# A change to a kernel

A Trainium2 kernel in raw Bass. Each change is traced through the code before it is run; then its result is given, and at the end why.

## The inputs

From the reference program:

~~~python
kernel_name = 'mk_adj_preln_d2_adj_r2_b007f1'
~~~

The reference program's inputs, by name, type and shape:

~~~text
x: float32 [64, 128, 128]
adj: float32 [128, 128]
L0_gnn_Wg0: float32 [128, 128]
L0_gnn_bg0: float32 [128]
L0_gnn_Wg1: float32 [128, 128]
L0_gnn_bg1: float32 [128]
L0_gnn_Wih: float32 [4, 512, 128]
L0_gnn_Whh: float32 [4, 512, 128]
L0_gnn_bih: float32 [4, 512]
L0_gnn_bhh: float32 [4, 512]
L1_gnn_W: float32 [3, 128, 128]
L1_gnn_bias: float32 [128]
~~~

## The kernel

This version passes the check below. Parts that the changes do not touch are left out, as marked.

~~~python
from collections import namedtuple
from contextlib import ExitStack
import concourse.bass as bass
from concourse import mybir
F32 = mybir.dt.float32
F32R = mybir.dt.float32r
ALU = mybir.AluOpType
ACT = mybir.ActivationFunctionType
B, T, D = 64, 128, 128
G = 16
GROUPS = B // G
HB = G // 2
STREAMS = 2
PACK = 512 // T
QUARTERS = 4
HBANKS = HB // PACK
EPS = 1e-5
PARTS = 3
SIDES = 2
QUADS = G // PACK
HALF = PACK // 2
END_PIECES = ((0, 2), (2, 3), (3, 4))
I, F, C, O = range(4)
FIRST_STEP = (I, C, O)
LATER_STEP = (I, C, F, O)
F_READ = LATER_STEP.index(F) + 1
SKIPS = (1, 2, 3, 4)
def lstm_units():
    units = []
    for p in SKIPS:
        chunks = max(1, (T // p) * HB // 512)
        nw = (T // p) // chunks
        for c in range(chunks):
            for j in range(p):
                for s in range(STREAMS):
                    units.append((p, s, j, c * nw, nw, FIRST_STEP if j == 0 else LATER_STEP))
    return units
UNITS = lstm_units()
GATES_BEFORE = [sum(len(u[5]) for u in UNITS[:k]) for k in range(len(UNITS) + 1)]
GATES = GATES_BEFORE[-1]
def ends_last_skip(k):
    p, s, j = UNITS[k][:3]
    return p == SKIPS[-1] and j == p - 1
STEPS_OF = [2 if u[5] == FIRST_STEP else 3 if ends_last_skip(k) else 4 for k, u in enumerate(UNITS)]
STEPS_BEFORE = [sum(STEPS_OF[:k]) for k in range(len(UNITS) + 1)]
STEPS = STEPS_BEFORE[-1]
def last_unit(k, s):
    return next((n for n in range(k - 1, -1, -1) if UNITS[n][1] == s), None)
LAST_OF = [last_unit(len(UNITS), s) for s in range(STREAMS)]
LOWS = len(UNITS) - STREAMS
WARM = 16
TURN, VALUE, SUM, FORGET = "turn", "value", "sum", "forget"
Piece = namedtuple("Piece", ["what", "n", "s", "after"])
Plan = namedtuple("Plan", [
    "at",
    "f_after",
    "quads",
    "between",
    "mid",
    "late",
])
FILL = {4: 6, 9: 6}
LOW, OWN, ADD = "low", "own", "add"
LAST = QUADS - 1
ON_SCALAR = QUADS // 2
START = {(1, 3): (Piece(SUM, -1, 0, None),),
         (2, 2): (Piece(VALUE, 0, 1, None),), (3, 0): (Piece(VALUE, 1, 0, (SUM, -1)),),
         (3, 2): (Piece(VALUE, 2, 1, (VALUE, 0)),), (4, 0): (Piece(VALUE, 3, 0, (VALUE, 1)),),
         (4, 3): (Piece(SUM, 0, 0, (VALUE, 3)),),
         (5, 1): (Piece(VALUE, 4, 1, (VALUE, 2)),), (6, 1): (Piece(VALUE, 5, 1, (VALUE, 4)),),
         (6, 3): (Piece(VALUE, 6, 1, (VALUE, 5)),), (7, 3): (Piece(VALUE, 7, 0, (FORGET, 6)),),
         (8, 0): (Piece(VALUE, 8, 0, (VALUE, 7)),), (8, 3): (Piece(SUM, 1, 1, (FORGET, 7)),),
         (9, 3): (Piece(VALUE, 9, 0, (VALUE, 8)),), (10, 3): (Piece(VALUE, 10, 1, (SUM, 1)),),
         (11, 3): (Piece(VALUE, 11, 0, (FORGET, 10)),), (14, 3): (Piece(SUM, 2, 1, (FORGET, 13)),)}
TURN_AT = {(1, 1): 0, (4, 1): 1, (6, 0): 2, (10, 0): 3}
START_F = {6: (SUM, 0), 7: (VALUE, 6), 10: (VALUE, 9), 11: (VALUE, 10), 12: (VALUE, 11)}
START_BETWEEN = {0: ((LOW, 0),), 1: ((ADD, -1),), 14: ((ADD, 2),)}
START_MID = {0: ((OWN, -1),), 4: ((LOW, 1),), 5: ((ADD, 0),), 7: ((OWN, 1),), 9: ((ADD, 1),), 12: ((OWN, 2),)}
START_LATE = {4: ((OWN, 0),), 5: ((LOW, 2),), 9: ((LOW, 3),)}
STEADY = Plan(
    at={**START, (12, 3): (Piece(VALUE, 12, 1, (FORGET, 11)),), (13, 3): (Piece(VALUE, 13, 0, (FORGET, 12)),),
        (15, 1): (Piece(VALUE, 14, 0, (VALUE, 13)),), (16, 3): (Piece(VALUE, 15, 1, (SUM, 2)),)},
    f_after={**START_F, 13: (VALUE, 12), 16: (VALUE, 14), 17: (VALUE, 15)},
    quads=QUADS, between=START_BETWEEN, mid=START_MID, late=START_LATE)
LATE = Plan(at=START, f_after={**START_F, 17: (SUM, 2)}, quads=LAST,
            between=START_BETWEEN, mid=START_MID, late=START_LATE)
PLANS = (None,) + (GROUPS - 2) * (STEADY,) + (LATE,)
def on_pool(g, q):
    return g == GROUPS - 1 and q < ON_SCALAR
def shifts_to(q):
    return q + 1 - ON_SCALAR
def present(g, n):
    return g > 0 or n >= 0
POOL_SKIPS = 3
LATE_HIGH_AT = {6: ("wi",), 7: ("wh",), 16: ("wl",)}
LATE_LOW_AT = {7: ("wi",), 9: ("wh",), 18: ("wl",)}
LATE_ORDER = ("wi", "wh", "wl")
CELL_EARLY = (1, 2, 15)
FIRST_CELL_EARLY = (1, 2, 3, 15)
IN_HALVES = (7, 13)
LN_STATS_AT = {3: range(0, 3), 5: range(3, 5), 6: range(5, 9), 10: range(9, 12), 11: range(12, G)}
LN_COMBINE_AT = 11
LN_APPLY_AT = {12: (0, 1), 16: (2, 3, 4), 17: (5, 6, 7), 18: (8, 9, 10), 19: (11, 12, 13), 20: (14, 15)}
FIRST_STATS_AT = {4: range(0, 3), 5: range(3, 6), 6: range(6, 8), 8: (8,), 9: (9,), 10: (10,), 11: range(11, 14),
                  12: range(14, G)}
FIRST_COMBINE_AT = {6: 0, 14: 1}
FIRST_APPLY_AT = {7: (0, 1), 8: (2, 3), 9: (4, 5), 10: (6, 7), 16: (8, 9), 17: (10, 11), 18: (12, 13), 19: (14, 15)}
FIRST_RELU_AT = {12: 0, 20: 1}
FIRST_U_AT = 15
LN_RELU_AT = {18: 0, 20: 1}
def program(nc, x_tbd, x_dbt, adj_t, adj_diag, wg0, bg0_col, wg1, bg1, wih_t, whh_t, bih_t, bhh_t, w_l1, bias, bias_row, out_tbd):
    with ExitStack() as ctx:
        def sb(name, shape, dt=F32):
            return ctx.enter_context(nc.sbuf_tensor(name, shape, dt))
        def sem(name):
            return ctx.enter_context(nc.semaphore(name))
        X = sb("X", [T, B, D])
        H0 = sb("H0", [T, G, D])
        H3 = sb("H3", [T, G, D])
        HTH = sb("HTH", [128, 2, PACK * T], F32R)
        HTL = sb("HTL", [128, 2, PACK * T], F32R)
        U = sb("U", [128, STREAMS, HB * T])
        Z = sb("Z", [128, STREAMS, HB * T])
        Y = sb("Y", [T, STREAMS, HB * D])
        HH = sb("HH", [128, STREAMS, T, HB], F32R)
        HL = sb("HL", [128, STREAMS, T, HB], F32R)
        HF = sb("HF", [128, STREAMS, HB // 2, T, 2])
        SH = sb("SH", [128, STREAMS, 512], F32R)
        SL = sb("SL", [128, STREAMS, 512], F32R)
        GT = sb("GT", [128, STREAMS, 4, 512])
        CS = sb("CS", [128, STREAMS, 512])
        IC = sb("IC", [128, STREAMS, 512])
        TC = sb("TC", [128, STREAMS, 512])
        HT = sb("HT", [128, STREAMS, 512])
        WI = sb("WI", [D, 4, 4 * D])
        WH = sb("WH", [D, 3, 4 * D])
        WIH = sb("WIH", [D, 4, 4 * D], F32R)
        WIL = sb("WIL", [D, 4, 4 * D], F32R)
        WHH = sb("WHH", [D, 3, 4 * D], F32R)
        WHL = sb("WHL", [D, 3, 4 * D], F32R)
        ADJ = sb("ADJ", [T, T])
        ADJ2 = sb("ADJ2", [T, SIDES, T])
        DIAG = sb("DIAG", [T, 1])
        WG0 = sb("WG0", [D, D])
        WG1 = sb("WG1", [D, D])
        WL1 = sb("WL1", [D, PARTS, D])
        WLH = sb("WLH", [D, PARTS, D], F32R)
        WLL = sb("WLL", [D, PARTS, D], F32R)
        BG0 = sb("BG0", [D, 1])
        BG0T = sb("BG0T", [D, T])
        BG1 = sb("BG1", [T, D])
        BIAS = sb("BIAS", [T, D])
        BI = sb("BI", [D, 16])
        BH = sb("BH", [D, 16])
        BG = sb("BG", [D, 16])
        ONES = sb("ONES", [T, D])
        IDENT = sb("IDENT", [128, 128])
        ST1 = sb("ST1", [T, G, 6])
        MINUS1 = sb("MINUS1", [T, G])
        SHIFT1 = sb("SHIFT1", [T, G])
        VE1 = sb("VE1", [T, G])
        RS1 = sb("RS1", [T, G])
        ST2 = sb("ST2", [T, G, 6])
        MINUS2 = sb("MINUS2", [T, G])
        LN = sb("LN", [T, 5, G])
        VE2 = sb("VE2", [T, G])
        RS2 = sb("RS2", [T, G])
        NHALF = sb("NHALF", [T, G])
        PS = ctx.enter_context(nc.psum_tensor("PS", [128, 8, 512], F32))
        MEANS = nc.dram_tensor("means", (GROUPS - 1, STREAMS, HB * T), F32, kind="Internal").ap()
        x_first = sem("x_first")
        x_quarter = [sem(f"x_quarter{q}") for q in range(QUARTERS)]
        x_rest = sem("x_rest")
        w_adj = sem("w_adj")
        w_gcn = sem("w_gcn")
        w_ih = sem("w_ih")
        w_hh = sem("w_hh")
        late_high = sem("late_high")
        late_low = sem("late_low")
        w_late = sem("w_late")
        consts = sem("consts")
        split_w = sem("split_w")
        bias_ready = sem("bias_ready")
        rowsum_mm = sem("rowsum_mm")
        bn1 = sem("bn1")
        ln_step = sem("ln_step")
        var1 = sem("var1")
        rs1 = sem("rs1")
        shift1 = sem("shift1")
        norm1 = sem("norm1")
        h0_first = sem("h0_first")
        h0_ready = sem("h0_ready")
        u_mm = sem("u_mm")
        u_sb = sem("u_sb")
        u_first = sem("u_first")
        z_mm = sem("z_mm")
        z_sb = sem("z_sb")
        h1_ready = sem("h1_ready")
        y_mm = sem("y_mm")
        y_sb = sem("y_sb")
        out_ready = sem("out_ready")
        v_mm = sem("v_mm")
        h_high = sem("h_high")
        h_low = sem("h_low")
        gate_mm = sem("gate_mm")
        gate_act = sem("gate_act")
        lstm_step = sem("lstm_step")
        half_cell = sem("half_cell")
        half_tanh = sem("half_tanh")
        half_high = sem("half_high")
        half_forgot = sem("half_forgot")
        cell_ready = sem("cell_ready")
        tanh_ready = sem("tanh_ready")
        h_out = sem("h_out")
        t_mm = sem("t_mm")
        x2_ready = sem("x2_ready")
        bn2 = sem("bn2")
        var2 = sem("var2")
        rs2 = sem("rs2")
        pool_shifted = sem("pool_shifted")
        centred = sem("centred")
        xt_in = sem("xt_in")
        xt_summed = [sem(f"xt_summed{s}") for s in range(STREAMS)]
        xt_centred = [sem(f"xt_centred{s}") for s in range(STREAMS)]
        means_out = [sem(f"means_out{s}") for s in range(STREAMS)]
        bias_in = sem("bias_in")
        turn_mm = sem("turn_mm")
        turn_high = sem("turn_high")
        turn_low = sem("turn_low")
        value_mm = sem("value_mm")
        value_sb = sem("value_sb")
        own_ready = sem("own_ready")
        shifted_x = sem("shifted_x")
        out_mm = sem("out_mm")
        stored = sem("stored")
        COMBINE = 5
        def bank(s, n):
            return PS[:, 4 * s + n, :]
        def as_batches(ap):
            return ap.rearrange("p (b t) -> p b t", b=PACK)
        def windows(h, s, p, j, w0, nw):
            first = p * w0 + j
            return h[:, s, first:first + p * (nw - 1) + 1:p, :]
        def full_windows(s, p, j, w0, nw):
            first = p * w0 + j
            return HF[:, s, :, first:first + p * (nw - 1) + 1:p, :].rearrange("p c w e -> p w c e")
        def as_pairs(ap):
            return ap.rearrange("p w (c e) -> p w c e", e=2)
        def late_parts(what):
            if what == "wi":
                return WI[:, POOL_SKIPS, :], WIH[:, POOL_SKIPS, :], WIL[:, POOL_SKIPS, :]
            if what == "wh":
                return WH[:, POOL_SKIPS - 1, :], WHH[:, POOL_SKIPS - 1, :], WHL[:, POOL_SKIPS - 1, :]
            return WL1[:, :, :], WLH[:, :, :], WLL[:, :, :]
        def values(q):
            return (WI, WH)[q % 2]
        def quad(q):
            return slice(q * PACK, (q + 1) * PACK)
        def turned_x(q):
            return H3[:, quad(q), :].rearrange("p b t -> p (b t)")
        def turned_stream(s):
            return H3[:, s * HB:(s + 1) * HB, :].rearrange("p b t -> p (b t)")
        def of_batch(h, g, b):
            if g == GROUPS - 1:
                return h[:, b * T:(b + 1) * T]
            return h.rearrange("p (c t e) -> p c t e", c=HALF, e=2)[:, b // 2, :, b % 2]
        def wait_apart(eng, sem, count, met, met_count):
            count = count if isinstance(count, int) else eng.snap(count)
            eng.wait_ge(met, met_count)
            eng.wait_ge(sem, count)
        block = ctx.enter_context(nc.Block())
        @block.sync
        def _(sp):
            sp.dma_start(X[:, 0:HALF, :], x_tbd[:, 0:HALF, :]).then_inc(x_first, 16)
            for q in range(QUARTERS):
                part = slice(HALF if q == 0 else q * G // QUARTERS, (q + 1) * G // QUARTERS)
                sp.dma_start(X[:, part, :], x_tbd[:, part, :]).then_inc(x_quarter[q], 16)
                if q == 0:
                    sp.dma_start(ADJ[:, :], adj_t).then_inc(w_adj, 16)
            sp.dma_start(WG0[:, :], wg0).then_inc(w_gcn, 16)
            sp.dma_start(BG0[:, :], bg0_col).then_inc(w_gcn, 16)
            sp.dma_start(WG1[:, :], wg1).then_inc(w_gcn, 16)
            sp.dma_start(BG1[:, :], bg1.rearrange("(a n) -> a n", a=1).broadcast_to([T, D])).then_inc(w_gcn, 16)
            sp.dma_start(BI[:, :], bih_t).then_inc(w_gcn, 16)
            sp.dma_start(BH[:, :], bhh_t).then_inc(w_gcn, 16)
            sp.dma_start(WI[:, :, :], wih_t).then_inc(w_ih, 16)
            sp.dma_start(WH[:, :, :], whh_t).then_inc(w_hh, 16)
            sp.dma_start(WL1[:, :, :], w_l1).then_inc(w_late, 16)
            sp.dma_start(DIAG[:, :], adj_diag).then_inc(w_late, 16)
            sp.dma_start(BIAS[:, :], bias.rearrange("(a n) -> a n", a=1).broadcast_to([T, D])).then_inc(w_late, 16)
            for g in range(1, GROUPS):
                sp.dma_start(X[:, g * G:(g + 1) * G, :], x_tbd[:, g * G:(g + 1) * G, :]).then_inc(x_rest, 16)
            def load_turned(g):
                if g > 0:
                    sp.wait_ge(turn_low, QUADS * g)
                sp.dma_start(H3[:, :, :].rearrange("p b t -> p (b t)"), x_dbt[:, g, :]).then_inc(xt_in, 16)
            def spread_means(g, s):
                n = STREAMS * g + s
                sp.wait_ge(var2, 2 * n + 1)
                sp.dma_start(MEANS[g, s, :].rearrange("(c t e) -> t c e", c=HB // 2, e=2),
                             MINUS2[:, s * HB:(s + 1) * HB].rearrange("t (c e) -> t c e", e=2)).then_inc(means_out[s], 16)
            def store(i, quads):
                for q in quads:
                    pieces = END_PIECES if i == GROUPS - 1 and q == LAST else ((0, PACK),)
                    for n, (lo, hi) in enumerate(pieces):
                        if on_pool(i, q):
                            sp.wait_ge(pool_shifted, q + 1)
                        elif i == GROUPS - 1:
                            sp.wait_ge(shifted_x, shifts_to(q))
                        else:
                            sp.wait_ge(bias_in, 16 * (i + 1))
                        sp.wait_ge(out_ready, QUADS * i + q + 1 + n)
                        part = slice(i * G + q * PACK + lo, i * G + q * PACK + hi)
                        sp.dma_start(out_tbd[:, part, :], X[:, part, :]).then_inc(stored, 16)
            load_turned(0)
            for i in range(GROUPS - 1):
                for s in range(STREAMS):
                    spread_means(i, s)
                if i > 0:
                    store(i - 1, (LAST,))
                store(i, range(LAST))
                if i < GROUPS - 2:
                    load_turned(i + 1)
            store(GROUPS - 2, (LAST,))
            store(GROUPS - 1, range(QUADS))
            sp.wait_ge(stored, 16 * (GROUPS * QUADS + len(END_PIECES) - 1))
        @block.gpsimd
        def _(pool):
            pool.memset(ONES[:, :], 1.0).then_inc(consts, 1)
            pool.memset(NHALF[:, :], -0.5).then_inc(consts, 1)
            pool.memset(IDENT[:, :], 0.0).then_inc(consts, 1)
            pool.wait_ge(consts, 3)
            pool.affine_select(out=IDENT[:, :], in_=IDENT[:, :], compare_op=ALU.not_equal, fill=1.0,
                               base=0, pattern=[[-1, 128]], channel_multiplier=1).then_inc(consts, 1)
            def rstd(ve, var, count, rs, done, lo, hi):
                pool.wait_ge(var, count)
                pool.tensor_tensor(rs[:, lo:hi], ve[:, lo:hi], NHALF[:, lo:hi], ALU.pow).then_inc(done, 1)
            pool.wait_ge(consts, 2)
            for q in range(QUARTERS):
                part = slice(q * G // QUARTERS, (q + 1) * G // QUARTERS)
                rstd(VE1, var1, 2 * q + 2, RS1, rs1, part.start, part.stop)
                pool.wait_ge(rs1, q + 1)
                pool.tensor_tensor(SHIFT1[:, part], MINUS1[:, part], RS1[:, part], ALU.mult).then_inc(shift1, 1)
            pool.wait_ge(consts, 4)
            pool.wait_ge(w_adj, 16)
            for k, sign in enumerate((1, -1)):
                pool.affine_select(out=ADJ2[:, k, :], in_=ADJ[:, :], compare_op=ALU.is_gt, fill=0.0,
                                   base=0, pattern=[[-sign, T]], channel_multiplier=sign).then_inc(consts, 1)
            pool.wait_ge(w_ih, 16)
            done = 0
            for p in range(POOL_SKIPS):
                pairs = [(WI[:, p, :], WIH[:, p, :], WIL[:, p, :])]
                if p:
                    pool.wait_ge(w_hh, 16)
                    pairs.append((WH[:, p - 1, :], WHH[:, p - 1, :], WHL[:, p - 1, :]))
                for w, high, low in pairs:
                    pool.tensor_copy(high, w).then_inc(split_w, 1)
                    done += 1
                    pool.wait_ge(split_w, done)
                    pool.tensor_tensor(low, w, high.bitcast(F32), ALU.subtract).then_inc(split_w, 1)
                    done += 1
            def group(i):
                if i == 0:
                    for s in range(STREAMS):
                        rstd(VE1, var1, 2 * (QUARTERS + s + 1), RS1, rs1, HB * s, HB * s + HB)
                else:
                    rstd(VE1, var1, 2 * (QUARTERS + i + 2), RS1, rs1, 0, G)
                pool.wait_ge(xt_in, 16 * (i + 1))
                for s in range(STREAMS):
                    pool.wait_ge(lstm_step, STEPS * i + STEPS_BEFORE[LAST_OF[s] + 1])
                    pool.dma_start(turned_stream(s), HF[:, s, :, :, :].rearrange("p c t e -> p (c t e)"),
                                   accum_op=ALU.add).then_inc(xt_summed[s], 16)
                for s in range(STREAMS):
                    pool.wait_ge(xt_summed[s], 16 * (i + 1))
                    pool.wait_ge(means_out[s], 16 * (i + 1))
                    pool.dma_start(turned_stream(s), MEANS[i, s, :].rearrange("(a n) -> a n", a=1).broadcast_to(
                        [128, HB * T]), accum_op=ALU.add).then_inc(xt_centred[s], 16)
                    if i > 0:
                        pool.wait_ge(value_sb, G * (i - 1) + HB * (s + 1))
                    rstd(VE2, var2, 2 * STREAMS * i + 2 * s + 2, RS2, rs2, HB * s, HB * s + HB)
                pool.wait_ge(bn2, G * (i + 1))
                part = slice(i * G, (i + 1) * G)
                pool.dma_start(X[:, part, :].rearrange("t b d -> t (b d)"), bias_row.rearrange("(a n) -> a n", a=1).broadcast_to(
                    [T, G * D]), accum_op=ALU.add).then_inc(bias_in, 16)
            for i in range(GROUPS - 1):
                group(i)
            i = GROUPS - 1
            for q in range(QUADS):
                pool.wait_ge(value_sb, G * (i - 1) + PACK * (q + 1))
                rstd(VE2, var2, 2 * STREAMS * i + 2 * q + 2, RS2, rs2, PACK * q, PACK * q + PACK)
                if on_pool(i, q):
                    pool.wait_ge(w_late, 48)
                    pool.wait_ge(centred, q + 1)
                    part = slice(i * G + q * PACK, i * G + (q + 1) * PACK)
                    pool.tensor_tensor(X[:, part, :], X[:, part, :],
                                       BIAS[:, :].unsqueeze(1).broadcast_to([T, PACK, D]),
                                       ALU.add).then_inc(pool_shifted, 1)
        @block.tensor
        def _(pe):
            def graph_u(s, g, batches=range(HB)):
                first = isinstance(g, int) and g == 0
                if not first:
                    pe.wait_ge(h0_ready, STREAMS * (g - 1) + s + 1)
                for n in batches:
                    if first:
                        pe.wait_ge(h0_first, HB * s + n + 1)
                    ps = bank(n // PACK, F) if g == 1 and s == 0 else bank(s, 2 + n // PACK)
                    mm = pe.matmul(as_batches(ps)[:, n % PACK, :],
                                   H0[:, s * HB + n, :], ADJ[:, :], start=True, stop=True)
                    if n % PACK == PACK - 1:
                        mm.then_inc(u_mm, 1)
            def graph_z(s, g, after_transpose):
                first = isinstance(g, int) and g == 0
                for n in range(HBANKS):
                    if first and s == 0:
                        pe.wait_ge(u_first, n + 1)
                    else:
                        pe.wait_ge(u_sb, 2 * HBANKS * g + (s - 1) * HBANKS + n + 1)
                    if after_transpose:
                        pe.wait_ge(x2_ready, 2 * HBANKS * (g - 1) + s * HBANKS + n + 1)
                    pe.matmul(bank(s, n), WG0[:, :], U[:, s, 512 * n:512 * n + 512],
                              start=True, stop=True).then_inc(z_mm, 1)
            def graph_y(s, g):
                for n in range(HB):
                    if n % PACK == 0:
                        pe.wait_ge(h1_ready, 2 * HBANKS * g + s * HBANKS + n // PACK + 1)
                    mm = pe.matmul(as_batches(bank(s, 2 + n // PACK))[:, n % PACK, :],
                                   Z[:, s, T * n:T * n + T], WG1[:, :], start=True, stop=True)
                    if n % PACK == PACK - 1:
                        mm.then_inc(y_mm, 1)
            def graph_v(s, g):
                for n in range(HB):
                    if n % PACK == 0:
                        pe.wait_ge(y_sb, 2 * HBANKS * g + s * HBANKS + n // PACK + 1)
                    mm = pe.matmul(as_batches(bank(s, n // PACK))[:, n % PACK, :],
                                   Y[:, s, D * n:D * n + D], ADJ[:, :], start=True, stop=True)
                    if n % PACK == PACK - 1:
                        mm.then_inc(v_mm, 1)
            def unit(k, i, plan):
                p, s, j, w0, nw, gates = UNITS[k]
                prev = last_unit(k, s)
                n = nw * HB
                if prev is None:
                    pe.wait_ge(h_high, 2 * HBANKS * i + HBANKS * (s + 1))
                    pe.wait_ge(h_low, 2 * HBANKS * i + HBANKS * s + 1)
# ... lines 446 to 451 left out
                if isinstance(i, int) and i == 0 and k in FILL:
                    for n_fill in range(FILL[k]):
                        pe.matmul(bank(0, F)[:, 0:T], ONES[:, :], ONES[:, :], start=True, stop=True)
                if plan is None and k == FIRST_U_AT:
                    pe.wait_ge(gate_act, GATES * i + GATES_BEFORE[prev] + F_READ)
                    graph_u(0, i + 1)
                for m, q in enumerate(gates):
                    if plan is None and q == F and k in (FIRST_U_AT + 1, FIRST_U_AT + 2):
                        pe.wait_ge(u_sb, 2 * HBANKS * (i + 1) - HBANKS + k - FIRST_U_AT)
                    for piece in plan.at.get((k, m), ()) if plan else ():
                        last_piece(piece, i - 1)
                    if plan and q == F and k in plan.f_after:
                        wait_read(plan.f_after[k], i - 1)
                    if j == 0 and p > 1 and m == 0:
                        if plan is None and prev in IN_HALVES:
                            pe.wait_ge(half_high, IN_HALVES.index(prev) + 1)
                        pe.wait_ge(lstm_step, STEPS * i + STEPS_BEFORE[prev] + STEPS_OF[prev] - (1 if plan is None else 0))
                    if prev is not None:
                        read = UNITS[prev][5].index(q) if q in UNITS[prev][5] else 0
                        pe.wait_ge(gate_act, GATES * i + GATES_BEFORE[prev] + read + 1)
# ... lines 472 to 474 left out
                    pe.matmul(dst, WIL[:, p - 1, cols], x_high, start=False, stop=False)
                    if j == 0 and p > 1 and plan is None:
                        continue
                    if prev is None and m == 0:
                        pe.wait_ge(h_low, 2 * HBANKS * i + HBANKS * (s + 1))
                    if j == 0 and p > 1 and m == 0:
                        pe.wait_ge(h_out, LOWS * i + prev + 1)
                    mm = pe.matmul(dst, WIH[:, p - 1, cols], x_low, start=False, stop=(j == 0))
                    if j == 0:
                        mm.then_inc(gate_mm, 1)
                if j == 0 and p > 1 and plan is None:
                    pe.wait_ge(h_out, LOWS * i + prev + 1)
                    for q in gates:
                        pe.matmul(bank(s, q)[:, 0:n].rearrange("p (w b) -> p w b", b=HB),
                                  WIH[:, p - 1, q * D:q * D + D], x_low, start=False, stop=True).then_inc(gate_mm, 1)
                if j > 0:
                    pe.wait_ge(lstm_step, STEPS * i + STEPS_BEFORE[prev] + STEPS_OF[prev])
                    for q in gates:
# ... lines 493 to 501 left out
                        pe.matmul(dst, WHH[:, p - 2, cols], SL[:, s, 0:n], start=False,
                                  stop=True).then_inc(gate_mm, 1)
                for piece in plan.at.get((k, len(gates)), ()) if plan else ():
                    last_piece(piece, i - 1)
            def transpose_h(s, i, batches=range(HB)):
                pe.wait_ge(lstm_step, STEPS * i + STEPS_BEFORE[LAST_OF[s] + 1])
                for n in batches:
                    mm = pe.transpose(as_batches(bank(s, n // PACK))[:, n % PACK, :],
                                      HF[:, s, n // 2, :, n % 2], IDENT[:, :])
                    if n % PACK == PACK - 1:
                        mm.then_inc(t_mm, 1)
            def last_turn(g, q, ps):
                pe.wait_ge(centred, q + 1)
                for n in range(PACK):
                    mm = pe.transpose(as_batches(ps)[:, n, :], H3[:, q * PACK + n, :], IDENT[:, :])
                mm.then_inc(turn_mm, 1)
            def last_value(g, n, ps):
                q, b = divmod(n, PACK)
                if b == 0:
                    pe.wait_ge(turn_low, QUADS * g + q + 1)
                dst = ps[:, 0:PARTS * D]
                high, low = (of_batch(h[:, q % 2, :], g, b) for h in (HTH, HTL))
                w_high, w_low = (w[:, :, :].rearrange("p k e -> p (k e)") for w in (WLH, WLL))
                pe.matmul(dst, high, w_high, start=True, stop=False)
                pe.matmul(dst, high, w_low, start=False, stop=False)
                pe.matmul(dst, low, w_high, start=False, stop=True).then_inc(value_mm, 1)
            def last_side(g, q, k, ps, lo=0, hi=PACK):
                if k == 0:
                    pe.wait_ge(value_sb, G * g + q * PACK + hi)
                mm = pe.matmul(ps[:, lo * D:hi * D], ADJ2[:, k, :], values(q)[:, 1 + k, lo * D:hi * D],
                               start=(k == 0), stop=(k == SIDES - 1))
                if k == SIDES - 1 and (hi == PACK or (g == GROUPS - 1 and q == LAST)):
                    mm.then_inc(out_mm, 1)
            def last_sum(g, q, ps, lo=0, hi=PACK):
                for k in range(SIDES):
                    last_side(g, q, k, ps, lo, hi)
            def wait_read(after, g):
                what, n = after
                if what == TURN:
                    pe.wait_ge(turn_low, QUADS * g + n + 1)
                elif what == VALUE:
                    pe.wait_ge(value_sb, G * g + n + 1)
                elif what == SUM:
                    pe.wait_ge(out_ready, QUADS * g + n + 1)
                else:
                    pe.wait_ge(gate_act, GATES * g + GATES + GATES_BEFORE[n] + F_READ)
            def last_piece(piece, g):
                what, n, s, after = piece
                if not present(g, n):
                    return
                if after and present(g, after[1]):
                    wait_read(after, g)
                if what == VALUE:
                    last_value(g, n, bank(s, F))
                else:
                    last_sum(g, n, bank(s, F))
# ... lines 558 to 573 left out
            def units(i, plan):
                for k in range(len(UNITS)):
                    unit(k, i, plan)
            def next_graph(i):
# ... lines 578 to 588 left out
                for s in range(STREAMS):
                    graph_v(s, i + 1)
            units(0, None)
            pe.wait_ge(consts, 4)
            next_graph(0)
# ... lines 594 to 599 left out
            i = GROUPS - 1
            units(i, LATE)
            transpose_h(0, i, range(PACK, HB))
            last_value(i - 1, 12, bank(0, 2))
# ... lines 604 to 607 left out
            transpose_h(1, i)
            wait_read((VALUE, 12), i - 1)
            last_side(i - 1, LAST, 0, bank(0, 2), 0, HALF)
            def tail_turn(q):
                if q < 2:
                    pe.wait_ge(x2_ready, 2 * HBANKS * i + q + 1)
                else:
                    wait_read((TURN, q - 2), i)
                last_turn(i, q, bank(0, q % 2))
            def tail_values(q):
                for n in range(q * PACK, q * PACK + PACK):
                    if n < 3:
                        wait_read((VALUE, 13 + n), i - 1)
                    else:
                        wait_read((VALUE, n - 3), i)
                    last_value(i, n, (bank(0, 3), bank(1, 2), bank(1, 3))[n % 3])
            def tail_sum(q):
                if q < 2:
                    pe.wait_ge(x2_ready, 2 * HBANKS * i + HBANKS + q + 1)
                else:
                    wait_read((SUM, q - 2), i)
                last_sum(i, q, bank(1, q % 2), 0, HALF)
                last_sum(i, q, bank(1, q % 2), HALF, PACK)
            tail_turn(0)
            last_side(i - 1, LAST, 1, bank(0, 2), 0, HALF)
            last_sum(i - 1, LAST, bank(0, 2), HALF, PACK)
            tail_values(0)
            tail_turn(1)
# ... lines 636 to 642 left out
            tail_values(3)
            wait_read((SUM, 1), i)
            last_sum(i, LAST, bank(1, 1), *END_PIECES[0])
            wait_read((SUM, -1), i)
            last_sum(i, LAST, bank(0, 2), *END_PIECES[1])
            wait_read((TURN, 2), i)
            last_sum(i, LAST, bank(0, 0), *END_PIECES[2])
        @block.scalar
        def _(act):
            def relu_h0(s, g):
                act.wait_ge(norm1, G * (g - 1) + HB * (s + 1))
                part = H0[:, s * HB:(s + 1) * HB, :]
                act.activation(part, part, ACT.Relu).then_inc(h0_ready, 1)
            def copy_u(s, g, banks=range(HBANKS)):
                for n in banks:
                    act.wait_ge(u_mm, 2 * HBANKS * g + s * HBANKS + n + 1)
                    ps = bank(n, F) if g == 1 and s == 0 else bank(s, 2 + n)
                    act.activation(U[:, s, 512 * n:512 * n + 512], ps, ACT.Copy).then_inc(u_sb, 1)
            def relu_z(s, g):
                for n in range(HBANKS):
                    act.wait_ge(z_sb, 2 * HBANKS * g + s * HBANKS + n + 1)
                    part = Z[:, s, 512 * n:512 * n + 512]
                    act.activation(part, part, ACT.Relu).then_inc(h1_ready, 1)
            def high_h(s, g):
                for n in range(HBANKS):
                    act.wait_ge(v_mm, 2 * HBANKS * g + s * HBANKS + n + 1)
                    act.activation(HH[:, s, :, n * PACK:(n + 1) * PACK],
                                   as_batches(bank(s, n)).rearrange("p b t -> p t b"),
                                   ACT.Relu).then_inc(h_high, 1)
            def late_split_high(what):
                w, high, low = late_parts(what)
                if what == "wi":
                    act.wait_ge(w_ih, 16)
                    act.wait_ge(w_hh, 16)
                else:
                    act.wait_ge(w_late, 48)
                act.activation(high, w, ACT.Copy).then_inc(late_high, 1)
            def turn_up(g, q, ps):
                if g == GROUPS - 1:
                    act.wait_ge(turn_mm, q + 1)
                else:
                    act.wait_ge(xt_centred[q // HBANKS], 16 * (g + 1))
                act.activation(HTH[:, q % 2, :], ps, ACT.Relu).then_inc(turn_high, 1)
            def copy_value(g, n, ps):
                q, b = divmod(n, PACK)
                if b == 0 and QUADS * g + q >= 2:
                    act.wait_ge(own_ready, QUADS * g + q - 1)
                if g == GROUPS - 1 and b == 0:
                    act.wait_ge(rs2, STREAMS * g + q + 1)
                elif n % HB == 0:
                    act.wait_ge(rs2, STREAMS * g + n // HB + 1)
                act.wait_ge(value_mm, G * g + n + 1)
                act.activation(values(q)[:, 0:PARTS, b * D:b * D + D],
                               ps[:, 0:PARTS * D].rearrange("p (k e) -> p k e", k=PARTS), ACT.Copy,
                               scale=RS2[:, n:n + 1]).then_inc(value_sb, 1)
            def last_copy(piece, g):
                if piece.what == VALUE:
                    copy_value(g, piece.n, bank(piece.s, F))
            act.wait_ge(consts, 2)
# ... lines 702 to 713 left out
            def unit(k, i, plan):
                p, s, j, w0, nw, gates = UNITS[k]
                prev = last_unit(k, s)
                n = nw * HB
                if plan is None and j == 0 and prev is not None:
                    act.wait_ge(lstm_step, STEPS * i + STEPS_BEFORE[prev] + STEPS_OF[prev])
                elif p == 1 and prev is not None:
                    act.wait_ge(lstm_step, STEPS * i + STEPS_BEFORE[prev] + STEPS_OF[prev] - 1)
                if plan and j > 0:
                    for m in range(len(gates)):
                        if (k, m) in TURN_AT:
                            turn_up(i - 1, TURN_AT[k, m], turned_x(TURN_AT[k, m]))
                        for piece in plan.at.get((k, m), ()):
                            last_copy(piece, i - 1)
                for m, q in enumerate(gates):
                    if plan and j == 0 and (k, m) in TURN_AT:
                        turn_up(i - 1, TURN_AT[k, m], turned_x(TURN_AT[k, m]))
                    for piece in plan.at.get((k, m), ()) if plan and j == 0 else ():
                        last_copy(piece, i - 1)
                    act.wait_ge(gate_mm, GATES * i + GATES_BEFORE[k] + m + 1)
                    act.activation(GT[:, s, q, 0:n], bank(s, q)[:, 0:n],
                                   ACT.Tanh if q == C else ACT.Sigmoid,
                                   bias=BG[:, 4 * (p - 1) + q:4 * (p - 1) + q + 1]).then_inc(gate_act, 1)
                if plan is None and k in FIRST_RELU_AT:
                    relu_h0(FIRST_RELU_AT[k], i + 1)
                if plan is None and k in (FIRST_U_AT - 1, FIRST_U_AT):
                    copy_u(0, i + 1, range(k + 1 - FIRST_U_AT, k + 2 - FIRST_U_AT))
                for piece in plan.at.get((k, len(gates)), ()) if plan else ():
                    last_copy(piece, i - 1)
                done = 0
                if plan is None and k in IN_HALVES:
                    done = n // 2
                    act.wait_ge(half_cell, IN_HALVES.index(k) + 1)
# ... lines 747 to 749 left out
            def units(i, more, plan):
                for k in range(len(UNITS)):
                    unit(k, i, plan)
                    for what in LATE_HIGH_AT.get(k, ()) if plan is None else ():
                        late_split_high(what)
                    if more and plan and k in LN_RELU_AT:
                        relu_h0(LN_RELU_AT[k], i + 1)
            def next_graph(i):
                if i > 0:
                    copy_u(0, i + 1)
                copy_u(1, i + 1)
                relu_z(0, i + 1)
                relu_z(1, i + 1)
                high_h(0, i + 1)
                high_h(1, i + 1)
            units(0, True, None)
            next_graph(0)
            for i in range(1, GROUPS - 1):
                units(i, True, PLANS[i])
                next_graph(i)
            i = GROUPS - 1
            units(i, False, LATE)
            copy_value(i - 1, 12, bank(0, 2))
            copy_value(i - 1, 13, bank(0, 3))
            copy_value(i - 1, 14, bank(1, 2))
            copy_value(i - 1, 15, bank(1, 3))
            def tail_values(q):
                for n in range(q * PACK, q * PACK + PACK):
                    copy_value(i, n, (bank(0, 3), bank(1, 2), bank(1, 3))[n % 3])
            for q in range(QUADS):
                turn_up(i, q, bank(0, q % 2))
                tail_values(q)
        @block.vector
        def _(dve):
            def stats1(g, batches):
                for b in batches:
                    dve.bn_stats(ST1[:, b, :], X[:, g * G + b, :]).then_inc(bn1, 1)
            def combine(st, done, count, before, minus, ve, var, lo, hi):
# ... lines 788 to 794 left out
                dve.wait_ge(ln_step, before + 2)
                dve.tensor_scalar(minus[:, lo:hi], total, -0.5, None, ALU.mult).then_inc(var, 1)
                dve.wait_ge(ln_step, before + 4)
                dve.scalar_tensor_tensor(out=both, in0=square, scalar=D / 4, in1=spread,
# ... lines 799 to 801 left out
            def norm_h0(g, ready, batches):
                dve.wait_ge(rs1, ready)
                for b in batches:
                    dve.tensor_scalar(H0[:, b, :], X[:, g * G + b, :], MINUS1[:, b:b + 1], RS1[:, b:b + 1],
                                      ALU.add, ALU.mult).then_inc(norm1, 1)
            def bias_z(s, g):
                for n in range(HBANKS):
                    dve.wait_ge(z_mm, 2 * HBANKS * g + s * HBANKS + n + 1)
                    dve.tensor_tensor(as_batches(Z[:, s, 512 * n:512 * n + 512]), as_batches(bank(s, n)),
                                      BG0T[:, :].unsqueeze(1).broadcast_to([128, PACK, T]),
                                      ALU.add).then_inc(z_sb, 1)
            def bias_y(s, g, banks=range(HBANKS)):
                for n in banks:
                    dve.wait_ge(y_mm, 2 * HBANKS * g + s * HBANKS + n + 1)
                    dve.tensor_tensor(as_batches(Y[:, s, 512 * n:512 * n + 512]), as_batches(bank(s, 2 + n)),
                                      BG1[:, :].unsqueeze(1).broadcast_to([128, PACK, D]),
                                      ALU.add).then_inc(y_sb, 1)
            def low_h(s, g, banks=range(HBANKS)):
                for n in banks:
                    dve.wait_ge(h_high, 2 * HBANKS * g + s * HBANKS + n + 1)
                    part = slice(n * PACK, (n + 1) * PACK)
                    dve.scalar_tensor_tensor(out=HL[:, s, :, part],
                                             in0=as_batches(bank(s, n)).rearrange("p b t -> p t b"), scalar=0.0,
                                             in1=HH[:, s, :, part].bitcast(F32),
                                             op0=ALU.max, op1=ALU.subtract).then_inc(h_low, 1)
# ... lines 827 to 855 left out
            def hidden_parts(k):
                p, s, j, w0, nw, gates = UNITS[k]
                n = nw * HB
                if j == p - 1:
                    return (as_pairs(windows(HH, s, p, j, w0, nw)), as_pairs(windows(HL, s, p, j, w0, nw)),
                            full_windows(s, p, j, w0, nw))
                return SH[:, s, 0:n], SL[:, s, 0:n], HT[:, s, 0:n]
            def unit_hidden(k, i, direct):
# ... lines 864 to 866 left out
                high, low, full = hidden_parts(k)
                if i > 0 and last_unit(k, s) is None:
                    dve.wait_ge(xt_summed[s], 16 * i)
                done = 0
# ... lines 871 to 889 left out
            def unit_low(k, i):
                if ends_last_skip(k):
                    return
                high, low, full = hidden_parts(k)
                dve.wait_ge(lstm_step, STEPS * i + STEPS_BEFORE[k] + STEPS_OF[k])
                dve.tensor_tensor(low, full, high.bitcast(F32), ALU.subtract).then_inc(h_out, 1)
            def add_x(s, i, banks=range(HBANKS)):
                for n in banks:
                    dve.wait_ge(t_mm, 2 * HBANKS * i + s * HBANKS + n + 1)
                    part = bass.ds(i * G + s * HB + n * PACK, PACK)
                    dve.tensor_tensor(X[:, part, :], as_batches(bank(s, n)), X[:, part, :],
                                      ALU.add).then_inc(x2_ready, 1)
            def stats2(s, i, lo=0, hi=HB):
                wait_apart(dve, x2_ready, 2 * HBANKS * i + HBANKS * (s + 1), x_quarter[0], 16)
                for b in range(s * HB + lo, s * HB + hi):
                    dve.bn_stats(ST2[:, b, :], X[:, i * G + b, :]).then_inc(bn2, 1)
            def combine2(s, i):
                combine(ST2, bn2, G * i + HB * (s + 1), COMBINE * (QUARTERS + 3 * i + s + 2),
                        MINUS2, VE2, var2, s * HB, s * HB + HB)
            def combine_quad(q):
                i = GROUPS - 1
                combine(ST2, bn2, G * i + PACK * (q + 1), COMBINE * (QUARTERS + 3 * i + q + 1),
                        MINUS2, VE2, var2, q * PACK, q * PACK + PACK)
            def stats_quad(q):
                i = GROUPS - 1
                wait_apart(dve, x2_ready, 2 * HBANKS * i + q + 1, x_quarter[0], 16)
                for b in range(q * PACK, q * PACK + PACK):
                    dve.bn_stats(ST2[:, b, :], X[:, i * G + b, :]).then_inc(bn2, 1)
            def centre(g, q):
                wait_apart(dve, var2, 2 * STREAMS * g + 2 * q + 2, x_quarter[0], 16)
                part = bass.ds(g * G + q * PACK, PACK)
                dve.tensor_tensor(H3[:, quad(q), :], X[:, part, :],
                                  MINUS2[:, quad(q)].unsqueeze(2).broadcast_to([T, PACK, D]),
                                  ALU.add).then_inc(centred, 1)
            def turn_down(g, q, ps):
                dve.wait_ge(turn_high, QUADS * g + q + 1)
                dve.scalar_tensor_tensor(out=HTL[:, q % 2, :], in0=ps, scalar=0.0,
                                         in1=HTH[:, q % 2, :].bitcast(F32),
                                         op0=ALU.max, op1=ALU.subtract).then_inc(turn_low, 1)
            def add_bias(g, q):
                part = slice(g * G + q * PACK, g * G + (q + 1) * PACK)
                dve.tensor_tensor(X[:, part, :], X[:, part, :], BIAS[:, :].unsqueeze(1).broadcast_to([T, PACK, D]),
                                  ALU.add).then_inc(shifted_x, 1)
            def add_own(g, q, lo=0, hi=PACK):
                dve.wait_ge(value_sb, G * g + q * PACK + hi)
                if on_pool(g, q):
                    dve.wait_ge(pool_shifted, q + 1)
                elif g == GROUPS - 1:
                    dve.wait_ge(shifted_x, shifts_to(q))
                else:
                    dve.wait_ge(bias_in, 16 * ((QUADS * g + q) // QUADS + 1))
                part = bass.ds(g * G + q * PACK + lo, hi - lo)
                own = as_batches(values(q)[:, 0, :])[:, lo:hi, :]
                dve.scalar_tensor_tensor(out=X[:, part, :], in0=own, scalar=DIAG[:, 0:1],
                                         in1=X[:, part, :], op0=ALU.mult, op1=ALU.add).then_inc(own_ready, 1)
            def add_out(g, q, ps, lo=0, hi=PACK, n=0):
                if n < 2:
                    wait_apart(dve, own_ready, QUADS * g + q + 1 + n, x_quarter[0], 16)
                dve.wait_ge(out_mm, QUADS * g + q + 1 + n)
                part = slice(g * G + q * PACK + lo, g * G + q * PACK + hi)
                dve.tensor_tensor(X[:, part, :], as_batches(ps)[:, lo:hi, :], X[:, part, :],
                                  ALU.add).then_inc(out_ready, 1)
            def late_split_low(what):
                w, high, low = late_parts(what)
                dve.wait_ge(late_high, LATE_ORDER.index(what) + 1)
                dve.tensor_tensor(low, w, high.bitcast(F32), ALU.subtract).then_inc(late_low, 1)
# ... lines 956 to 968 left out
            dve.wait_ge(rowsum_mm, 1)
            dve.tensor_scalar(BG0T[:, :], bank(1, 0)[:, 0:T], BG0[:, 0:1], None, ALU.mult).then_inc(bias_ready, 1)
            dve.wait_ge(bias_ready, 2)
            bias_z(0, 0)
# ... lines 973 to 980 left out
            def home(plan, what, n):
                return next(bank(p.s, F) for ps in plan.at.values() for p in ps if (p.what, p.n) == (what, n))
            def last_step(what, g, q, plan):
                if not present(g, q):
                    return
                if what == LOW:
                    turn_down(g, q, turned_x(q))
                elif what == OWN:
                    add_own(g, q)
                else:
                    add_out(g, q, home(plan, SUM, q))
            def units(i, more, plan):
                for k in range(len(UNITS)):
                    cell_early = CELL_EARLY if plan else FIRST_CELL_EARLY
                    if k not in cell_early:
                        unit_cell(k, i)
                    for what, q in plan.mid.get(k, ()) if plan else ():
                        last_step(what, i - 1, q, plan)
                    stats_at, apply_at = (LN_STATS_AT, LN_APPLY_AT) if plan else (FIRST_STATS_AT, FIRST_APPLY_AT)
# ... lines 1000 to 1010 left out
                    if i == GROUPS - 1 and k == LAST_OF[1]:
                        stats_quad(0)
                    unit_hidden(k, i, plan is None)
                    for what, q in plan.between.get(k, ()) if plan else ():
                        last_step(what, i - 1, q, plan)
                    if k + 1 in cell_early:
                        unit_cell(k + 1, i)
                    unit_low(k, i)
                    for what in LATE_LOW_AT.get(k, ()) if plan is None else ():
                        late_split_low(what)
                    for what, q in plan.late.get(k, ()) if plan else ():
                        last_step(what, i - 1, q, plan)
            def next_graph(i):
# ... lines 1024 to 1035 left out
                low_h(1, i + 1)
            units(0, True, None)
            next_graph(0)
            for i in range(1, GROUPS - 1):
                units(i, True, PLANS[i])
                next_graph(i)
            i = GROUPS - 1
            units(i, False, LATE)
            for q in range(2):
                if q == 1:
# ... lines 1046 to 1050 left out
            add_x(1, i, range(1))
            add_own(i - 1, LAST)
            add_x(1, i, range(1, HBANKS))
            turn_down(i, 1, bank(0, 1))
# ... lines 1055 to 1061 left out
            centre(i, 3)
            add_out(i - 1, LAST, bank(0, 2))
            add_out(i, 0, bank(1, 0))
            add_own(i, 1)
# ... lines 1066 to 1069 left out
            add_out(i, 2, bank(1, 0))
            add_bias(i, LAST)
            add_own(i, LAST, 0, HALF)
            add_own(i, LAST, HALF, PACK)
            for n, (lo, hi) in enumerate(END_PIECES):
                add_out(i, LAST, (bank(1, 1), bank(0, 2), bank(0, 0))[n], lo, hi, n)
def kernel(**inputs):
    import numpy as np
# ... lines 1078 to 1081 left out
    def gates_t(w):
        return w.transpose(2, 0, 1)
# ... lines 1084 to 1102 left out
    for name, v in laid_out.items():
        v = np.ascontiguousarray(v)
        arrays[name] = v
        args.append(nc.dram_tensor(name, v.shape, _mybir.dt.from_np(v.dtype), kind="ExternalInput").ap())
    args.append(nc.dram_tensor("out_tbd", (T, B, D), _mybir.dt.float32, kind="ExternalOutput").ap())
# ... lines 1108 to 1111 left out
~~~

## The check

Each version is built for the chip and then run in the instruction-level simulator with its race detector on. The run must end, and the outputs must be finite and agree with the reference within bounds. A version can fail by a data race, a semaphore race, a deadlock, NaN or inf, wrong values, a read of memory that it has not written, or a refusal by the build. The simulator fills memory that was never written with NaN and refuses most reads of bytes that still belong to an earlier tile.

## Change 1, to the kernel above

~~~diff
--- before.py
+++ after.py
@@ -63,27 +63,27 @@
 LOW, OWN, ADD = "low", "own", "add"
 LAST = QUADS - 1
 ON_SCALAR = QUADS // 2
-START = {(1, 3): (Piece(SUM, -1, 0, None),),
-         (2, 2): (Piece(VALUE, 0, 1, None),), (3, 0): (Piece(VALUE, 1, 0, (SUM, -1)),),
-         (3, 2): (Piece(VALUE, 2, 1, (VALUE, 0)),), (4, 0): (Piece(VALUE, 3, 0, (VALUE, 1)),),
-         (4, 3): (Piece(SUM, 0, 0, (VALUE, 3)),),
-         (5, 1): (Piece(VALUE, 4, 1, (VALUE, 2)),), (6, 1): (Piece(VALUE, 5, 1, (VALUE, 4)),),
-         (6, 3): (Piece(VALUE, 6, 1, (VALUE, 5)),), (7, 3): (Piece(VALUE, 7, 0, (FORGET, 6)),),
-         (8, 0): (Piece(VALUE, 8, 0, (VALUE, 7)),), (8, 3): (Piece(SUM, 1, 1, (FORGET, 7)),),
-         (9, 3): (Piece(VALUE, 9, 0, (VALUE, 8)),), (10, 3): (Piece(VALUE, 10, 1, (SUM, 1)),),
-         (11, 3): (Piece(VALUE, 11, 0, (FORGET, 10)),), (14, 3): (Piece(SUM, 2, 1, (FORGET, 13)),)}
-TURN_AT = {(1, 1): 0, (4, 1): 1, (6, 0): 2, (10, 0): 3}
-START_F = {6: (SUM, 0), 7: (VALUE, 6), 10: (VALUE, 9), 11: (VALUE, 10), 12: (VALUE, 11)}
-START_BETWEEN = {0: ((LOW, 0),), 1: ((ADD, -1),), 14: ((ADD, 2),)}
-START_MID = {0: ((OWN, -1),), 4: ((LOW, 1),), 5: ((ADD, 0),), 7: ((OWN, 1),), 9: ((ADD, 1),), 12: ((OWN, 2),)}
-START_LATE = {4: ((OWN, 0),), 5: ((LOW, 2),), 9: ((LOW, 3),)}
+START = {(3, 3): (Piece(SUM, -2, 0, None),), (4, 3): (Piece(SUM, -1, 1, None),),
+         (6, 0): (Piece(VALUE, 0, 0, (SUM, -2)),), (6, 3): (Piece(VALUE, 1, 1, (SUM, -1)),),
+         (7, 0): (Piece(VALUE, 2, 1, (VALUE, 1)),), (7, 3): (Piece(VALUE, 3, 0, (FORGET, 6)),),
+         (8, 0): (Piece(VALUE, 4, 0, (VALUE, 3)),), (8, 3): (Piece(SUM, 0, 1, (FORGET, 7)),),
+         (9, 3): (Piece(VALUE, 5, 0, (VALUE, 4)),), (10, 3): (Piece(VALUE, 6, 1, (SUM, 0)),),
+         (11, 3): (Piece(VALUE, 7, 0, (FORGET, 10)),), (12, 3): (Piece(VALUE, 8, 1, (FORGET, 11)),),
+         (13, 3): (Piece(VALUE, 9, 0, (FORGET, 12)),), (14, 3): (Piece(SUM, 1, 1, (FORGET, 13)),),
+         (15, 1): (Piece(VALUE, 10, 0, (VALUE, 9)),), (16, 3): (Piece(VALUE, 11, 1, (SUM, 1)),)}
+TURN_AT = {(3, 0): 0, (6, 0): 1, (10, 0): 2, (13, 0): 3}
+START_F = {6: (VALUE, 0), 7: (VALUE, 2), 10: (VALUE, 5), 11: (VALUE, 6), 12: (VALUE, 7), 13: (VALUE, 8),
+           16: (VALUE, 10), 17: (VALUE, 11)}
+START_BETWEEN = {14: ((ADD, 1),)}
+START_MID = {0: ((OWN, -1),), 4: ((LOW, 0), (ADD, -2)), 5: ((ADD, -1),), 6: ((LOW, 1),), 7: ((OWN, 0),), 9: ((ADD, 0),),
+             10: ((LOW, 2),), 12: ((OWN, 1),), 13: ((LOW, 3),), 17: ((OWN, 2),)}
 STEADY = Plan(
-    at={**START, (12, 3): (Piece(VALUE, 12, 1, (FORGET, 11)),), (13, 3): (Piece(VALUE, 13, 0, (FORGET, 12)),),
-        (15, 1): (Piece(VALUE, 14, 0, (VALUE, 13)),), (16, 3): (Piece(VALUE, 15, 1, (SUM, 2)),)},
-    f_after={**START_F, 13: (VALUE, 12), 16: (VALUE, 14), 17: (VALUE, 15)},
-    quads=QUADS, between=START_BETWEEN, mid=START_MID, late=START_LATE)
-LATE = Plan(at=START, f_after={**START_F, 17: (SUM, 2)}, quads=LAST,
-            between=START_BETWEEN, mid=START_MID, late=START_LATE)
+    at={**START, (17, 3): (Piece(VALUE, 12, 0, (FORGET, 16)),), (18, 3): (Piece(VALUE, 13, 1, (FORGET, 17)),),
+        (19, 3): (Piece(VALUE, 14, 0, (FORGET, 18)),), (20, 3): (Piece(VALUE, 15, 1, (FORGET, 19)),)},
+    f_after={**START_F, 18: (VALUE, 12), 19: (VALUE, 13), 20: (VALUE, 14), 21: (VALUE, 15)},
+    quads=QUADS, between=START_BETWEEN, mid=START_MID, late={})
+LATE = Plan(at={**START, (18, 3): (Piece(SUM, 2, 1, (FORGET, 17)),)}, f_after={**START_F, 19: (SUM, 2)}, quads=LAST,
+            between=START_BETWEEN, mid=START_MID, late={18: ((ADD, 2),)})
 PLANS = (None,) + (GROUPS - 2) * (STEADY,) + (LATE,)
 def on_pool(g, q):
     return g == GROUPS - 1 and q < ON_SCALAR
@@ -317,11 +317,11 @@
                 for s in range(STREAMS):
                     spread_means(i, s)
                 if i > 0:
-                    store(i - 1, (LAST,))
-                store(i, range(LAST))
+                    store(i - 1, range(HBANKS, QUADS))
+                store(i, range(HBANKS))
                 if i < GROUPS - 2:
                     load_turned(i + 1)
-            store(GROUPS - 2, (LAST,))
+            store(GROUPS - 2, range(HBANKS, QUADS))
             store(GROUPS - 1, range(QUADS))
             sp.wait_ge(stored, 16 * (GROUPS * QUADS + len(END_PIECES) - 1))
         @block.gpsimd
~~~

### Trace

1. Diff, in order.
 - START becomes a new table of SUM and VALUE pieces on banks (0,F) and (1,F), now with SUM -2.
 - TURN_AT moves the HTH writes to (3,0), (6,0), (10,0), (13,0).
 - START_F changes the PE waits in front of the F gates.
 - BETWEEN/MID move the LOW, OWN and ADD steps, which use HTL, X, own_ready, out_ready. late is emptied.
 - STEADY gets VALUE 12..15 at units 17..20. LATE gets SUM 2 at (18,3) and ADD 2 late at 18.
 - SP stores quads 2,3 of the previous group, then 0,1 of this one.

2. Units from lstm_units: 0-3 p=1; 4,5 then 6,7 p=2; 8,9 / 10,11 / 12,13 p=3; 14,15 / 16,17 / 18,19 / 20,21 p=4. Even is s=0, odd s=1. Units 0-5, 8, 9, 14, 15 have three gates and no F, so (k,3) falls after all gates there. Elsewhere (k,3) lies after the first F matmuls and before O. All 16 values appear once in STEADY; LATE has 0..11, and the tail does 12..15.

3. Is the negative quad addressed correctly? `values(q)` gives -2%2=0, WI, and -1%2=1, WH. These match quads 2 and 3 of group g-1. SUM -2 waits `value_sb >= 16g-4`, which is value 11 of the previous group; SUM -1 waits 16g. With g=0, `present` skips both the pieces and the steps. `home` finds SUM -2 and -1 in both plans, and SUM 2 in LATE. The addresses hold.

4. Are own_ready and out_ready still counted in quad order? OWN runs -1 (mid 0), 0 (7), 1 (12), 2 (17), then -1 in the next group: 4g, 4g+1, 4g+2, 4g+3. ADD runs -2 (mid 4), -1 (mid 5), 0 (mid 9), 1 (between 14). For g=1 ADD -2 needs own_ready 3, given at unit 17 of the group before, and brings out_ready to 3. LATE adds ADD 2 after OWN 2, and the tail adds LAST. PE issues SUM in that same order, so out_mm agrees.

5. Bank (0,F) in sequence: SUM -2 (3,3), VALUE 0 after SUM -2, F6 after VALUE 0, VALUE 3 after FORGET 6, VALUE 4 after 3, VALUE 5 after 4, F10 after VALUE 5, VALUE 7 after FORGET 10, F12 after VALUE 7, VALUE 9 after FORGET 12, VALUE 10 after 9, F16 after VALUE 10, VALUE 12 after FORGET 16, F18 after VALUE 12, VALUE 14 after FORGET 18, F20 after VALUE 14. Every reuse has a wait on the reader.
 SUM -2 has `after` None. The previous reader is ACT's F of unit 20. Unit 2's PE wait `gate_act >= GATES*i + ...` needs ACT to be past unit 0 of this group, and ACT is strict FIFO per the Trainium skill (TensorE: Matmul & The Clock Gate). That orders it.

6. Bank (1,F): SUM -1 (4,3), VALUE 1 after it, VALUE 2 after 1, F7 after VALUE 2, SUM 0 after FORGET 7, VALUE 6 after SUM 0, F11 after VALUE 6, VALUE 8 after FORGET 11, F13 after VALUE 8, SUM 1 after FORGET 13, VALUE 11 after SUM 1, F17 after VALUE 11, VALUE 13 after FORGET 17, F19 after VALUE 13, VALUE 15 after FORGET 19, F21 after VALUE 15. In LATE: SUM 2 after FORGET 17, F19 after SUM 2. No gap. With g=0 the missing SUMs leave only reads already past, by the gate_act waits of step 5.

7. Does a copy overwrite WI or WH too soon?
 - VALUE 0 rewrites WI: `own_ready >= 4g-1` covers OWN 2 of the previous group, and PE waited for out_ready of SUM -2.
 - VALUE 4 rewrites WH: own_ready 4g (OWN -1), and VALUE 1 waited for SUM -1.
 - VALUE 8 rewrites WI: own_ready 4g+1, and VALUE 6 waited for SUM 0.
 - VALUE 12 rewrites WH: own_ready 4g+2, and VALUE 11 waited for SUM 1.
 - Tail value 0 of group 3 asks own_ready 11, given by OWN 2 at unit 17; F19 already waited for SUM 2.
 All are covered on both readers.

8. HTH and HTL slots. turn_up 2 at ACT unit 10 follows copy 3 in unit 7, and that copy's value_mm proves values 0-3 read. turn_up 3 at 13 follows copy 7 at 11. turn_up 0 and 1 follow the previous group's copies 11 and 15. LOW waits for turn_high, which carries the same order to HTL. The consumers: VALUE 0 at 6 after LOW 0 (mid 4), VALUE 4 at 8 after LOW 1 (mid 6), VALUE 8 at 12 after LOW 2 (mid 10), VALUE 12 at 17 after LOW 3 (mid 13). Each is earlier in the schedule.

9. Can a cycle arise? For j>0 ACT does every copy before its own gates. Unit 6: copy 1 needs PE at (6,3), which needs F6 → copy 0 (ahead on ACT) and out_ready of SUM -1 → DVE mid 5 → gates of unit 5, earlier on ACT. Unit 16: copy 11 needs SUM 1's ADD at between 14, which needs units up to 14 and OWN 1. Unit 17: copy 12 needs FORGET 16, already past, and own_ready 4g+2 from mid 12. Unit 20: FORGET 19 is past on ACT. LATE F19 waits for ADD 2 after unit_low(18), which needs PE only up to 18. OWN 2 at mid 17 needs value_sb 16g+12, from ACT unit 16. PE gates of j>0 signal only in the second phase, and no piece there waits for them. No cycle in the printed code.

10. SP and Pool. Iteration 0: store(0; 0,1) needs out_ready 2, in units 1, then load_turned(1) needs turn_low 4 (LOW 3 at mid 13). Iteration 1: spread_means(1) after units 1's statistics, store(0; 2,3) needs out_ready 3,4 in units 2, store(1; 0,1) 5,6, load_turned(2) turn_low 8. Iteration 2: spread_means(2), store(1; 2,3), store(2; 0,1) in units 3. After the loop come quads 2,3 of group 2. Every quad is stored once, so the stored total of 16*(16+2) is kept. Does any means spread stand behind a store that needs it? No: stores for units i end before the statistics after units i. Pool's RS2 rewrite waits for value_sb, reached with VALUE 15 at unit 20. bias_in for OWN -1 is 16g, given in the previous group.

11. H3: load_turned waits for all four LOWs, which follow turn_high, so both readers are done. In the last group `centre` is on DVE after LOW 3. MINUS2 is rewritten after xt_centred, which ACT met before turn_high.

12. Partly left out: unit, unit_cell, unit_hidden, units, next_graph, combine, kernel. The values of `quads` are unchanged, and the values made before the tail remain 16 and 12.

13. Weighing: the riskiest new access is the delayed SUM -2 reading WI a group later, against VALUE 0's copy. It is closed by `Piece(VALUE, 0, 0, (SUM, -2))` and by `act.wait_ge(own_ready, QUADS * g + q - 1)`. No fault was found, so a pass is expected, with the omitted lines as the remaining risk.

Verdict before the run: it passes the check (chance of passing: 88 in 100).

### Result

The version passed the check. It also gave the right result on a Trainium2 chip.

## Why change 1 passed

A near version deadlocked:

~~~text
DeadlockException: Deadlock detected!
simulate(): machine quiescent with 21 timeline(s) still parked — deadlock:
  core 0 I-121: parked on SemWait { wait: SyncWait { sync_type: semaphore, id: 133, ant_name: Some("out_ready"), wait_mode: sem_ge_imm, wait_value: Some(11), wait_reg: None }, receive_overhead_ns: 0 }
  core 0 I-257: parked on SemWait { wait: SyncWait { sync_type: semaphore, id: 150, ant_name: Some("var2"), wait_mode: sem_ge_imm, wait_value: Some(14), wait_reg: None }, receive_overhead_ns: 35 }
[cut]
~~~

From that version to this one:

~~~diff
--- before.py
+++ after.py
@@ -84,5 +84,5 @@
     quads=QUADS, between=START_BETWEEN, mid=START_MID, late={})
 LATE = Plan(at={**START, (18, 3): (Piece(SUM, 2, 1, (FORGET, 17)),)}, f_after={**START_F, 19: (SUM, 2)}, quads=LAST,
-            between=START_BETWEEN, mid={**START_MID, 19: ((ADD, 2),)}, late={})
+            between=START_BETWEEN, mid=START_MID, late={18: ((ADD, 2),)})
 PLANS = (None,) + (GROUPS - 2) * (STEADY,) + (LATE,)
 def on_pool(g, q):
~~~

The tightest place is SUM 2 in LATE. PE issues it at `(18, 3)` into `bank(1, F)`, and `19: (SUM, 2)` in `f_after` then holds unit 19's F gate until `out_ready` reaches 4·2+2+1 = 11. Only DVE's ADD 2 gives that value.

In `units`, DVE runs `unit_cell(k, i)` before `plan.mid.get(k, ())` for any k outside `CELL_EARLY = (1, 2, 15)`. The near version put ADD 2 in mid 19, behind `unit_cell(19)`. That cell needs unit 19's gates, which PE cannot finish while it waits for ADD 2. The body of `unit_cell` is left out, but `unit_cell(19)` is the only DVE work between late 18 and mid 19, and the message fits: `out_ready` never reaches 11. Two queues wait for that value, PE at F19 and SP in `store(GROUPS - 2, range(HBANKS, QUADS))` for quad 2. The printed line, I-121, has a lower number than the Pool wait, so it is likely SP's store, a consequence, with PE's line in the part that was cut. The one on `var2` 14 is likely Pool's `rstd` for quad 0 of the last group, also a consequence.

With `late={18: ((ADD, 2),)}`, ADD 2 runs after `unit_low(18, i)` and before `unit_cell(19)`. Its inputs come earlier: own_ready 11 from OWN 2 at mid 17, and out_mm 11 from the SUM at `(18, 3)`. The deciding rule comes from the code: what PE waits for before a unit's gates must stand ahead of that unit's cell on DVE. The other waits keep it: ADD -2 at 4 and ADD -1 at 5 before unit 6, ADD 0 at 9 before unit 10, ADD 1 between 14 before unit 16.

The trace in hindsight. The forecast was right. Step 9 decided it: "LATE F19 waits for ADD 2 after unit_low(18)".

Step 5 is false in "The previous reader is ACT's F of unit 20". After those units, `next_graph` runs `graph_v`, which writes `bank(s, n // PACK)`, so `bank(0, 1)`, the F bank, was last read by `high_h` and by DVE's `low_h`. The gate_act argument leaves out the DVE reader. PE's `h_high` wait and `pe.wait_ge(h_low, 2 * HBANKS * i + HBANKS * (s + 1))` in unit 0 close it; the same wait in unit 1 covers SUM -1. Step 6 has the same gap where it says that with g=0 the reads are past "by the gate_act waits of step 5"; the `h_low` waits are what covers DVE's reads there too.

Step 9 also rested on the left-out bodies of `unit_cell` and `unit_hidden`. The result settles its doubt about a cycle in the simulator, and the right result was also seen on a chip.

To carry over. When a step that frees a PSUM bank is rescheduled between hand-written engine queues, check that it stands on its own queue ahead of the first instruction that needs output from the work waiting for that bank; here, mid of unit 19 is too late and late of unit 18 is not.
